# A change to a kernel

A Trainium2 kernel in raw Bass. Each change is traced through the code before it is run; then its result is given, and at the end why.

## The inputs

The reference program's inputs, by name, type and shape:

~~~text
x: float32 [6250, 96]
src: int32 [200000]
dst: int32 [200000]
edge_attr_32: float32 [200000, 32]
L0_gnn_W: float32 [96, 96]
L0_gnn_att_src: float32 [4, 24]
L0_gnn_att_dst: float32 [4, 24]
L0_gnn_gat_bias: float32 [96]
L0_gnn_proj_W: float32 [96, 96]
L0_gnn_proj_b: float32 [96]
L0_gnn_ln_g: float32 [96]
L0_gnn_ln_b: float32 [96]
L1_gnn_W1_msg: float32 [96, 96]
L1_gnn_W1_edge: float32 [32, 96]
L1_gnn_W1_root: float32 [96, 96]
L1_gnn_b1: float32 [96]
L1_gnn_W2_msg: float32 [96, 96]
L1_gnn_W2_edge: float32 [32, 96]
L1_gnn_W2_root: float32 [96, 96]
L1_gnn_b2: float32 [96]
L2_gnn_W1_l: float32 [96, 96]
L2_gnn_b1: float32 [96]
L2_gnn_W1_r: float32 [96, 96]
L2_gnn_W2_l: float32 [96, 96]
L2_gnn_b2: float32 [96]
L2_gnn_W2_r: float32 [96, 96]
L3_gnn_W1: float32 [96, 96]
L3_gnn_b1: float32 [96]
L3_gnn_W2: float32 [96, 96]
L3_gnn_b2: float32 [96]
L3_gnn_W3: float32 [96, 96]
L3_gnn_b3: float32 [96]
~~~

## The kernel

This version passes the check below. Parts that the changes do not touch are left out, as marked.

~~~python
from contextlib import ExitStack
import concourse.bass as bass
from concourse import mybir
P = 128
NODES = 6250
EDGES = 200000
DIM = 96
HEADS = 4
HDIM = DIM // HEADS
EDGE_DIM = 32
NB = -(-NODES // P)
NPAD = NB * P
# ... lines 13 to 15 left out
S = 8
T = -(-EDGES // (P * 2 * S)) * 2 * S
EPAD = P * T
ITERS = T // (2 * S)
SLOTS = 2 * ITERS
# ... lines 21 to 30 left out
GROUPS = NPAD // GN
BG = P // GN
TILES = EPAD // BF
# ... lines 34 to 39 stand in the diff
ROW_BYTES = 2 * CW
CH = 392
CHUNKS = STEPS // CH
TB_TILES = 7
assert HALF == CS * 2 * ITERS and CHUNKS * CH == STEPS and CW == CH
# ... lines 45 to 56 left out
PHASE_COLS = [W0 + HEADS, DIM] + [2 * DIM] * 4 + [DIM] * 3
# ... lines 58 to 62 left out
RING = 4
LAPS = SLOTS // RING
assert LAPS * RING == SLOTS
K9 = S + 1
AD_FIRST = 14 * S
COLUMNS_SLOT = 12
PIECES_FROM = 4
SPLIT_BITS, SPLIT_MULT, SPLIT_SHIFT = 5, 2675, 17
assert all(((e >> SPLIT_BITS) * SPLIT_MULT) >> SPLIT_SHIFT == e // T for e in range(EPAD + 1))
def out_group_base(phase, kind):
    n = 0
    for f in range(9):
        if f == phase and kind == "rows":
            return n
        n += NG
# ... lines 78 to 81 left out
def build(nc, x, src, dst, dst_before, src_tiles, dst_tiles, edge_attr, att_W, att_src, att_dst, gat_bias, proj_WT, proj_b, ln_g, ln_b,
# ... lines 83 to 85 left out
    def sb(name, shape, dt=F32):
        return ctx.enter_context(nc.sbuf_tensor(name, shape, dt))
    def sem(name):
        return ctx.enter_context(nc.semaphore(name))
# ... lines 90 to 93 left out
    counts16 = nc.dram_tensor("counts16", ((NB + 1) * P * BG, CW), BF16, kind="Internal").ap()
    counts = nc.dram_tensor("counts", ((NB + 1) * P * BG, CW), F32, kind="Internal").ap()
# ... lines 96 to 101 left out
    psX = ctx.enter_context(nc.psum_tensor("psX", [P, 1024], F32))
    psB = ctx.enter_context(nc.psum_tensor("psB", [P, 512], F32))
    weights = psB[:, 0:HEADS * K9].rearrange("p (h k) -> p h k", h=HEADS)
    X = sb("X", [P, NB, DIM])
    CG = sb("CG", [P, 4 * S * W0 + NB * DIM])
    C = CG[:, 4 * S * W0:].rearrange("p (b w) -> p b w", w=DIM)
    TB = sb("TB", [P, NB * W0])
    TB0 = TB[:, :].rearrange("p (b w) -> p b w", w=W0)
    TBW = TB[:, 0:NB * DIM].rearrange("p (b w) -> p b w", w=DIM)
    EG = sb("EG", [P, NB * W0])
# ... lines 112 to 120 left out
    BUF = sb("BUF", [P, 6 * T])
    SRC = BUF[:, 0:T].bitcast(I32)
    reset, same = BUF[:, T:2 * T], BUF[:, 2 * T:3 * T]
    BEYOND = BUF[:, 2 * T:6 * T].bitcast(BF16).rearrange("p (s n) -> p s n", s=2)
    STAGE = BUF[:, 3 * T:3 * T + 2 * 5 * CH].rearrange("p (s a k) -> p s a k", s=2, a=5)
    EA = BUF[:, 2 * T:2 * T + 4 * P].rearrange("p (s a m) -> p s a m", s=2, a=2)
    ring0 = 2 * T + 4 * P
    RHS = BUF[:, ring0:ring0 + CS * CW].bitcast(BF16).rearrange("p (j a c) -> p j a c", j=CS, a=2)
    LO = BUF[:, ring0 + CS * CW:ring0 + CS * (CW + P)].bitcast(BF16).rearrange("p (j a c) -> p j a c", j=CS, a=2)
    ring1 = ring0 + CS * (CW + P)
# ... lines 131 to 137 stand in the diff
    RHS32 = BUF[:, 0:2 * CW].rearrange("p (a c) -> p a c", a=2)
    LO32 = BUF[:, 2 * CW:2 * CW + 2 * P].rearrange("p (a c) -> p a c", a=2)
    ACC32 = BUF[:, 2 * CW + 2 * P:3 * CW + 2 * P]
    STEP = EG[:, 0:5 * HALF].rearrange("p (a k) -> p a k", a=5)
    ADDR = EG[0:1, 5 * HALF:6 * HALF].bitcast(I32)
    ROWS0 = CG[:, 0:RING * S * W0].rearrange("p (r k w) -> p r k w", r=RING, k=S)
    ROWSW = CG[:, 0:RING * S * DIM].rearrange("p (r k w) -> p r k w", r=RING, k=S)
    G = CG[:, 0:2 * S * W0].rearrange("p (s w) -> p s w", s=2)
    H = CG[:, 2 * S * W0:4 * S * W0].rearrange("p (s w) -> p s w", s=2)
    PARTS = CG[:, 0:NB * 3 * DIM // 2].bitcast(BF16).rearrange("p (b w) -> p b w", w=3 * DIM)
# ... lines 148 to 150 left out
    iota16 = sb("iota16", [P, CH], F16)
# ... lines 152 to 155 left out
    terms = sb("terms", [P, 2, HEADS, K9])
    maxima = sb("maxima", [P, 1 + HEADS * K9])
    max9 = maxima[:, 1:].rearrange("p (h k) -> p h k", k=K9)
    EX = sb("EX", [P, 2, 2, HEADS, K9])
    reset_heads = sb("reset_heads", [P, 2, HEADS, K9])
    WR = sb("WR", [DIM + 1, 9, 2 * DIM])
    WE = sb("WE", [P, 2, 4, DIM])
# ... lines 163 to 166 left out
    XTQ = sb("XTQ", [P, 2 * GB * P])
    XT = XTQ[0:DIM + 1, 0:2 * GB * P].rearrange("k (j m) -> k j m", j=2)
    STG = sb("STG", [P, 2 * GB * DIM])
    state_cols = [STG[:, 0:SW * K9].rearrange("p (c k) -> p c k", k=K9), XTQ[:, 0:SW * K9].rearrange("p (c k) -> p c k", k=K9)]
    state_flat = [STG[:, 0:SW * K9], XTQ[:, 0:SW * K9]]
    max_cols = [STG[:, 0:DIM * K9].rearrange("p (c k) -> p c k", k=K9), XTQ[:, 0:DIM * K9].rearrange("p (c k) -> p c k", k=K9)]
# ... lines 173 to 176 left out
    reset_cols = reset_flat.rearrange("p (c k) -> p c k", k=K9)
# ... lines 178 to 181 left out
    ones = sb("ones", [P, P])
# ... lines 183 to 228 left out
    RAW_T = BUF[:, 3 * T:3 * T + TB_TILES * BF].bitcast(I32)
# ... lines 230 to 233 left out
    TILE_PARTS = C[:, :, :].rearrange("p b d -> p (b d)")[:, 0:4 * TB_TILES * BF // 2].bitcast(BF16).rearrange(
# ... lines 235 to 240 left out
    BELOW = EG[:, 2 * GB * RUN:3 * GB * RUN].rearrange("p (j r) -> p j r", j=GB)
    KEY = EG[0:NB, 3600:3600 + 2 * P].bitcast(I32).rearrange("p (a m) -> p a m", a=2)
    SHIFT = SEL16[:, 0:4 * P].bitcast(F32).rearrange("p (a m) -> p a m", a=2)
    psO = ctx.enter_context(nc.psum_tensor("psO", [P, 2048], F32))
    psA = ctx.enter_context(nc.psum_tensor("psA", [P, 512], F32))
    OUTG = psO[:, 0:GB * OUT_COLS].rearrange("p (j c) -> p j c", c=OUT_COLS)
    ETERM = psO[:, :].rearrange("p (s b c) -> p s b c", s=2, b=2)
    psM = [psA, psB, psX]
    SAME = psO[:, 0:T]
    step_sums = [psA[:, 0:CW], psB[:, 0:CW], psX[:, 512:512 + CW]]
    STEP_PS = psO[:, :].rearrange("p (a k) -> p a k", a=4)[:, :, 0:CH]
    inputs_loaded = sem("inputs_loaded")
    pads_zeroed = sem("pads_zeroed")
    consts_made = sem("consts_made")
    filled = sem("filled")
    weights_made = sem("weights_made")
# ... lines 257 to 280 left out
    ad_made = sem("ad_made")
    ad_stored = sem("ad_stored")
    ad_scattered = sem("ad_scattered")
# ... lines 284 to 290 stand in the diff
    ends8_loaded = sem("ends8_loaded")
    before_ready = sem("before_ready")
    before_used = sem("before_used")
# ... lines 294 to 303 left out
    onehot_ready = sem("onehot_ready")
    counted = sem("counted")
    acc_ready = sem("acc_ready")
    flushed = [sem(f"flushed{j}") for j in range(CS)]
# ... lines 308 to 324 left out
    eterm_used = sem("eterm_used")
    scanned = sem("scanned")
    pass_begun = sem("pass_begun")
    resets_ready = sem("resets_ready")
    scales_made = sem("scales_made")
    scales_ready = sem("scales_ready")
# ... lines 331 to 337 stand in the diff
    normed = sem("normed")
    sqrt_in = sem("sqrt_in")
    sqrt_done = sem("sqrt_done")
# ... lines 341 to 343 left out
    dve_step = sem("dve_step")
# ... lines 345 to 362 left out
    input_loads += [(WE[c * EDGE_DIM:(c + 1) * EDGE_DIM, m, c, :], w) for m, w in enumerate((m1_edge, m2_edge)) for c in range(4)]
# ... lines 364 to 371 left out
    def load_blocks(eng, name, n, exact16):
        half = slice(0, BLOCK // 2) if name == "sp" else slice(BLOCK // 2, BLOCK)
        def load(i, j):
            B = n * NB + j
# ... lines 376 to 389 left out
    def _(pool):
# ... lines 391 to 407 left out
        def gather_slot(u, tab, rows_in):
            for k in range(S):
                pool.indirect_dma_start(
                    out=rows_in[:, u % RING, k, :], out_offset=None, in_=tab,
                    in_offset=bass.IndirectOffsetOnAxis(ap=SRC[:, u * S + k:u * S + k + 1], axis=0)).then_inc(
# ... lines 413 to 444 left out
        for q in range(GATHER_PASSES):
# ... lines 446 to 450 left out
            for r in range(RING):
                pool.wait_ge(hist_stored[r], 16 * LAPS * (q + 1))
# ... lines 453 to 455 left out
            if q in MAX_PASSES:
                for j in range(CS):
                    pool.wait_ge(flushed[j], 16 + 16 * (MAX_PASSES.index(q) + 1) * 2 * ITERS)
# ... lines 459 to 466 left out
    def _(sp):
# ... lines 468 to 473 left out
        sp.dma_start(ad_starts.rearrange("(p a t) h -> p a (t h)", p=P, a=HEADS),
                     H[:, :, :].rearrange("p s w -> p (s w)")[:, 0:T].unsqueeze(1).broadcast_to([P, HEADS, T])
# ... lines 476 to 484 left out
        def edge_pass(q):
            if q in MAX_PASSES:
                m = MAX_PASSES.index(q)
                if m == 0:
                    for c in range(2):
                        sp.wait_ge(stage_stored[c], 32)
# ... lines 491 to 497 stand in the diff
                sp.dma_start(ADDR, step_rows[:, m * HALF:(m + 1) * HALF]).then_inc(steps_loaded, 16)
                if m == 0:
                    sp.wait_ge(acc_zeroed, 1)
                    for j in range(CS):
                        sp.dma_start(counts16[TRASH + j:TRASH + j + P * BG - BG + 1:BG, :], ACC[:, j, :]).then_inc(flushed[j], 16)
                sp.wait_ge(steps_loaded, 32 * (m + 1))
# ... lines 504 to 510 stand in the diff
                if q in MAX_PASSES:
# ... lines 512 to 518 stand in the diff
        sp.dma_start(ad_nodes.rearrange("(b p) h -> p b h", p=P), ADN[:, :, :]).then_inc(ad_stored, 16)
        for a, tiles in enumerate((src_tiles, dst_tiles)):
            sp.dma_start(RAW[:, a, :].rearrange("p (b m) -> p b m", b=TB_TILES),
                         tiles.rearrange("(b p) m -> p b m", p=P)).then_inc(tiles_loaded, 16)
# ... lines 523 to 541 left out
        for j in range(CS):
            sp.wait_ge(flushed[j], 16 + 16 * 2 * 2 * ITERS)
# ... lines 544 to 546 left out
        with sp.If(flag == 1):
            for m in range(2):
                if m:
                    sp.wait_ge(again_flushed, 16 * HALF + 16)
                sp.dma_start(STEP, step_cols[:, :, m * HALF:(m + 1) * HALF]).then_inc(again_steps_loaded, 16)
                sp.dma_start(ADDR, step_rows[:, m * HALF:(m + 1) * HALF]).then_inc(again_steps_loaded, 16)
                sp.wait_ge(again_steps_loaded, 32 * (m + 1))
                with sp.Fori(0, HALF) as k:
                    sp.wait_ge(again_acc, k + (m * HALF + 1))
                    sp.sem_inc(turn["sp"], 1)
# ... lines 557 to 578 left out
    def _(pe):
        def node_phase(f):
            cols = PHASE_COLS[f]
            base = out_group_base(f, "rows")
            rowsrc = X if f in (ATT, MAX1, MEAN1, GCN1) else C if f in (PROJ, MAX2) else EGW
            bias = f in (PROJ, MAX1, MAX2, MEAN1, MEAN2)
            depth = DIM + 1 if bias else DIM
            def transpose_group(g):
# ... lines 587 to 589 left out
                elif g:
                    pe.wait_ge(xt_copied, g)
                for k in range(GB):
                    mm = pe.transpose(psX[0:DIM, k * P:(k + 1) * P], rowsrc[:, g * GB + k, :], ident[:, :])
                mm.then_inc(transposed, 1)
            def multiply_group(g):
                pe.wait_ge(xt_copied, f * NG + g + 1)
                pe.wait_ge(out_used, g + (base + 1))
                for k in range(GB):
                    mm = pe.matmul(OUTG[:, k, 0:cols], XT[0:depth, g % 2, k * P:(k + 1) * P], WR[0:depth, f, 0:cols],
                                   start=True, stop=f != PROJ)
                    if f == PROJ:
                        mm = pe.matmul(OUTG[:, k, 0:cols], ident[:, :], X[:, g * GB + k, :], start=False, stop=True)
                mm.then_inc(out_ready, 1)
# ... lines 604 to 615 left out
        def edge_terms(q):
            m = MAX_PASSES.index(q)
            pe.wait_ge(out_used, out_group_base({1: MAX1, 2: MAX2}[q], "carry") + 1)
            for u in range(SLOTS):
# ... lines 620 to 637 stand in the diff
                sums = psM[B % 3]
                pe.wait_ge(sums_used, i * 3 + (B + 1))
                pe.sem_inc(turn["pe"], 1)
                pe.wait_ge(block_loaded[B % 3], i * 32 + 32 * (B // 3 + 1))
                pe.sem_inc(turn["pe"], 1)
                if not exact16:
                    pe.matmul(sums[:, 0:3 * DIM], ident[:, :], NOUGHT, start=True, stop=False, skip_group_check=True)
                for b in range(NB):
                    if first and b % GB == 0:
                        pe.wait_ge(parts_made, n * NG + b // GB + 1)
                    if exact16:
                        mm = pe.matmul(sums[:, 0:3 * DIM], CNT16[:, B % 3, b:b + NB * (P - 1) + 1:NB], PARTS[:, b, :],
                                       start=b == 0, stop=b == NB - 1, skip_group_check=True)
                    else:
                        mm = pe.matmul(sums[:, 0:DIM], CNT[:, b:b + NB * (P - 1) + 1:NB], TBW[:, b, :],
                                       start=False, stop=b == NB - 1, skip_group_check=True)
                mm.then_inc(sums_ready, 1)
# ... lines 655 to 660 left out
        def count_and_sum_again():
            for m in range(2):
                with pe.Fori(0, HALF) as k:
                    pe.wait_ge(again_hot, k * 4 + 4 * (m * HALF + 1))
                    pe.sem_inc(turn["pe"], 1)
                    pe.matmul(psA[:, 0:CW], LO[:, 0, 0, :], RHS[:, 0, 0, :], start=True, stop=False)
                    pe.matmul(psA[:, 0:CW], LO[:, 0, 1, :], RHS[:, 0, 1, :], start=False, stop=True).then_inc(again_counted, 1)
            pe.wait_ge(again_acc, STEPS)
            with pe.Fori(0, NB) as b:
# ... lines 670 to 674 left out
                for h in range(NB):
                    mm = pe.matmul(psA[:, 0:DIM], CNT[:, h:h + NB * (P - 1) + 1:NB], TBW[:, h, :],
                                   start=False, stop=h == NB - 1, skip_group_check=True)
                mm.then_inc(again_used, 1)
        small = [0]
        def carries(f, q):
# ... lines 681 to 684 left out
            if q == 0:
                pe.transpose(psA[0:SW, 0:P], F0[:, 0:SW], ident[:, :])
                pe.transpose(psA[0:SW, P:2 * P], F0[:, W0:W0 + SW], ident[:, :]).then_inc(small_done, 1)
                wait_small()
                pe.transpose(psB[:, 0:SW], QT[:, 2, :], ident[0:SW, 0:SW])
                pe.transpose(psB[:, P:P + SW], QT[:, 0, :], ident[0:SW, 0:SW]).then_inc(small_done, 1)
            else:
                pe.transpose(psA[0:DIM, 0:P], ROWSW[:, RING - 1, S - 1, :], ident[:, :]).then_inc(small_done, 1)
                wait_small()
                pe.transpose(psB[:, 0:DIM], QT[0:DIM, 0, :], ident[0:DIM, 0:DIM]).then_inc(small_done, 1)
# ... lines 695 to 697 left out
            with pe.Fori(0, NG) as g:
                pe.wait_ge(out_used, g + (base + 1))
                pe.sem_inc(turn["pe"], 1)
                for j in range(GB):
                    for a in range(3):
                        mm = pe.matmul(OUTG[:, j, 0:width], SEL16[:, bass.ds(g * (GB * P) + j * P, P)],
                                       Q_PARTS[:, a, 0:width], start=a == 0, stop=a == 2)
                mm.then_inc(out_ready, 1)
        def step_columns():
            hots = 0
            for c in range(CHUNKS):
# ... lines 709 to 715 left out
                for n, b in enumerate(blocks):
                    hots += 1
                    pe.wait_ge(hot_ready, hots)
                    hot = TILE_HOT[:, n, :]
                    for h in range(2):
# ... lines 721 to 723 left out
                        mm = pe.matmul(STEP_PS[:, 2 + h, :], TILE_PARTS[:, 3, b, h, :], hot,
                                       start=b == blocks[0], stop=b == blocks[-1])
                    mm.then_inc(hot_used, 1)
# ... lines 727 to 729 left out
        def add_sample(j, last):
            for b in range(NB):
                mm = pe.matmul(psA[:, b:b + 1], BEYOND[:, j, b * P:(b + 1) * P], ones_b[:, 0:1], start=False, stop=last,
                               skip_group_check=True)
            mm.then_inc(beyond_added, 1)
# ... lines 735 to 748 left out
        pe.matmul(psB[:, 0:NB], SHIFT[:, 1, :], start_next[:, 1:NB + 1], start=False, stop=True).then_inc(small_done, 1)
        small[0] += 1
        pe.wait_ge(small_ready, small[0])
        pe.matmul(psA[0:W0, 0:P], ones[:, 0:W0], wdiag[:, :], start=True, stop=True).then_inc(small_done, 1)
        small[0] += 1
        pe.wait_ge(small_ready, small[0])
        for b in range(NB):
            mm = pe.matmul(psB[:, b:b + 1], SEL16[:, b * P:(b + 1) * P], ones_b[:, 0:1], start=True, stop=True)
        mm.then_inc(small_done, 1)
# ... lines 758 to 760 left out
        for f in (MAX1, MAX2, MEAN1, MEAN2, GCN1, GCN2, GCN3):
# ... lines 762 to 766 left out
            else:
                n = q - GATHER_PASSES
                if n == 0:
# ... lines 770 to 772 left out
                    pe.transpose(psO[0:1, 0:P], most_all[:, :], ident[:, :]).then_inc(small_done, 1)
# ... lines 774 to 784 left out
    def _(act):
        def rows_transposed(f, g):
# ... lines 787 to 789 left out
            if f == PROJ:
                nc.scalar.activation(XT[0:DIM, g % 2, :], psX[0:DIM, 0:GB * P], ACT.Identity,
                                     bias=gbT[:, 0:1]).then_inc(xt_copied, 1)
            else:
                nc.scalar.copy(XT[0:DIM, g % 2, :], psX[0:DIM, 0:GB * P]).then_inc(xt_copied, 1)
        def root_rows(f, g):
            act.wait_ge(table_made, PASS_OF_PHASE[f] * NG + g + 1)
            nc.scalar.copy(R[:, g * GB:(g + 1) * GB, :], OUTG[:, :, DIM:2 * DIM]).then_inc(out_used, 1)
        def node_phase(f, first=0):
# ... lines 799 to 804 left out
        def attention_pass():
            stored_rows = hist0.rearrange("(p t) w -> p t w", p=P)
            def head_resets(u):
                nc.scalar.copy(reset_heads[:, u % 2, :, 1:K9],
                               reset[:, u * S:(u + 1) * S].unsqueeze(1).broadcast_to([P, HEADS, S])).then_inc(resets_ready, 1)
            def rows_back(u):
                nc.scalar.copy(ROWS0[:, u % RING, :, 0:SW],
                               state_cols[u % 2][:, :, 1:K9].rearrange("p c k -> p k c")).then_inc(block_done[u % RING], 1)
            def store(u):
                act.wait_ge(block_done[u % RING], u // RING + 1)
                act.dma_start(stored_rows[:, u * S:(u + 1) * S, :], ROWS0[:, u % RING, :, :]).then_inc(hist_stored[u % RING], 16)
# ... lines 816 to 819 left out
            for u in range(SLOTS):
                if u:
                    act.wait_ge(scanned, u)
# ... lines 823 to 825 left out
                if u + 2 < SLOTS:
                    head_resets(u + 2)
                act.wait_ge(scales_made, u + 1)
                nc.scalar.copy(scales[:, :, 1:K9].rearrange("p (h w) k -> p h w k", w=HW),
                               EX[:, u % 2, 0, :, 1:K9].unsqueeze(2).broadcast_to([P, HEADS, HW, S])).then_inc(scales_ready, 1)
# ... lines 831 to 842 left out
            act.wait_ge(scanned, SLOTS)
            rows_back(SLOTS - 1)
            store(SLOTS - 1)
# ... lines 846 to 853 stand in the diff
            def store(u):
                act.wait_ge(block_done[u % RING], q * LAPS + u // RING + 1)
                act.dma_start(stored_rows[:, u * S:(u + 1) * S, :], ROWSW[:, u % RING, :, :]).then_inc(hist_stored[u % RING], 16)
            act.wait_ge(out_ready, out_group_base(f, "rows") + NG)
# ... lines 858 to 885 stand in the diff
        exps = [2 * ITERS]
        def exp(ap):
            exps[0] += 1
# ... lines 889 to 895 left out
        def deviations(blocks):
            roots[0] += 1
            act.wait_ge(sqrt_in, roots[0])
            nc.scalar.activation(stat[:, 1, blocks], stat[:, 1, blocks], ACT.Sqrt, bias=eps[:, 0:1],
                                 scale=1.0 / DIM).then_inc(sqrt_done, 1)
        def normalise(V, g, done):
            for b in range(g * GB, (g + 1) * GB):
                last = nc.scalar.activation(V[:, b, :], V[:, b, :], ACT.Identity, bias=stat[:, 0, b:b + 1], scale=stat[:, 1, b:b + 1])
            last.then_inc(done, 1)
# ... lines 905 to 918 left out
        nc.scalar.copy(SAME, same).then_inc(same_copied, 1)
# ... lines 920 to 922 left out
        def projected_rows(g):
            act.wait_ge(out_ready, out_group_base(PROJ, "rows") + g + 1)
            nc.scalar.copy(C[:, g * GB:(g + 1) * GB, :], OUTG[:, :, 0:DIM]).then_inc(out_used, 1)
# ... lines 926 to 949 left out
        for f in (MAX1, MAX2, MEAN1, MEAN2, GCN1, GCN2, GCN3):
# ... lines 951 to 964 left out
            else:
                n = PASS_OF_PHASE[f] - GATHER_PASSES
                if n == 0:
                    act.wait_ge(end_free, GATHER_PASSES)
                    for j in range(CS):
                        act.wait_ge(flushed[j], 16 + 16 * 2 * 2 * ITERS)
# ... lines 971 to 981 left out
    def _(dve):
        steps = [0, 0]
        def link(ins, behind=0):
            steps[0] += 1
            ins.then_inc(dve_step, 1)
            dve.wait_ge(dve_step, steps[1] + (steps[0] - behind))
# ... lines 988 to 991 left out
        tt = nc.vector.tensor_tensor
        ts = nc.vector.tensor_scalar
        stt = nc.vector.scalar_tensor_tensor
        nc.vector.memset(X[96:P, NB - 1, :], 0.0).then_inc(pads_zeroed, 1)
        nc.vector.memset(WE[:, :, :, :], 0.0).then_inc(pads_zeroed, 1)
# ... lines 997 to 1002 left out
        for j in range(SAMPLES):
            if j >= 2:
                dve.wait_ge(beyond_added, j - 1)
            ts(BEYOND[:, j % 2, :], NODE_IOTA, samples[:, j:j + 1], None, ALU.is_gt).then_inc(beyond_ready, 1)
# ... lines 1007 to 1010 left out
        link(ts(run_f[:, :], psA[:, 0:NB], -1.0, 0.0, ALU.add, ALU.max))
# ... lines 1012 to 1015 left out
        link(nc.vector.memset(ones[:, :], 1.0))
# ... lines 1017 to 1031 left out
        for a in range(2):
            link(tt(attp[:, a, :].rearrange("k (h w) -> k h w", w=HDIM),
                    WR[0:DIM, ATT, 0:SW].rearrange("k (h w) -> k h w", w=HW)[:, :, 0:HDIM],
                    attv[:, a, :].rearrange("k (h w) -> k h w", w=HDIM), ALU.mult))
            link(nc.vector.reduce_sum(WR[0:DIM, ATT, SW + a * HEADS:SW + (a + 1) * HEADS],
                                      attp[:, a, :].rearrange("k (h w) -> k h w", w=HDIM), AX.X))
        dve.sem_inc(weights_made, 1)
        dve.sem_inc(out_used, 1)
# ... lines 1040 to 1047 stand in the diff
            rest = EGW[:, here, :]
            link(nc.vector.tensor_copy(PARTS[:, here, 0:DIM], TBW[:, here, :]))
            link(tt(rest, TBW[:, here, :], PARTS[:, here, 0:DIM], ALU.subtract))
# ... lines 1051 to 1053 left out
        def squares(blocks):
            link(tt(mean_m2[:, blocks, :], halves[:, blocks, 1:3], halves[:, blocks, 4:6], ALU.add))
            link(tt(stat[:, 0, blocks], halves[:, blocks, 1], halves[:, blocks, 4], ALU.subtract))
            link(tt(stat[:, 0, blocks], stat[:, 0, blocks], stat[:, 0, blocks], ALU.mult))
            link(stt(stat[:, 1, blocks], stat[:, 0, blocks], DIM / 4.0, mean_m2[:, blocks, 1], ALU.mult, ALU.add))
            dve.sem_inc(sqrt_in, 1)
        def scales_of(blocks):
# ... lines 1061 to 1063 left out
            link(stt(stat[:, 0, blocks], mean_m2[:, blocks, 0], -0.5, stat[:, 1, blocks], ALU.mult, ALU.mult))
            dve.sem_inc(scales_known, 1)
        def take_rows(f, g):
            here = slice(g * GB, (g + 1) * GB)
            dve.wait_ge(out_ready, g + (out_group_base(f, "rows") + 1))
            if f in PASS_OF_PHASE:
                if f in (GCN1, GCN2, GCN3):
                    tt(TBW[:, here, :], OUTG[:, :, 0:DIM], dis[:, here].unsqueeze(2).broadcast_to([P, GB, DIM]),
                       ALU.mult).then_inc(table_made, 1)
                else:
                    ts(TBW[:, here, :], OUTG[:, :, 0:DIM], 1.0, None, ALU.mult).then_inc(table_made, 1)
# ... lines 1075 to 1090 left out
        for g in range(NG):
# ... lines 1092 to 1095 left out
            ts(ADN[:, here, :], OUTG[:, :, W0:W0 + HEADS], 1.0, None, ALU.mult).then_inc(out_used, 1)
# ... lines 1097 to 1125 left out
        def groups_before(c):
# ... lines 1127 to 1129 left out
            for col in range(GB):
                ts(BEFORE[:, col, :], iota16[:, :], tile_ends[:, c, col:col + 1], None, ALU.is_ge).then_inc(before_ready, 1)
        hots = [0]
        def pick_tiles(c):
# ... lines 1134 to 1136 left out
            for n, b in enumerate(tile_blocks(c)):
                ts(TILE_HOT[:, n, :], TK, node_f[:, b:b + 1], None, ALU.is_equal).then_inc(hot_ready, 1)
                hots[0] += 1
        def take_columns(c):
            group = group_of_steps(c)
            dve.wait_ge(hot_used, hots[0])
            if c >= 2:
                dve.wait_ge(stage_stored[c % 2], 16)
            for h in range(2):
                stt(STAGE[:, c % 2, h, :], group, -float(CW), STEP_PS[:, h, :], ALU.mult, ALU.add).then_inc(cols_taken, 1)
# ... lines 1147 to 1247 left out
        def step(ins):
            steps[0] += 1
            ins.then_inc(dve_step, 1)
        def attention_pass():
            def logits(u):
# ... lines 1253 to 1255 left out
                dve.wait_ge(gathered[r], 16 * S * (u // RING + 1))
                link(tt(z.rearrange("p h k -> p k h"), ROWS0[:, r, :, SW:W0], AD[:, here, :], ALU.add))
                step(stt(z, z, 0.2, z, ALU.mult, ALU.max))
                dve.wait_ge(resets_ready, u + 1)
                dve.wait_ge(dve_step, steps[0])
# ... lines 1261 to 1265 left out
                tt(EX[:, b, :, :, :].rearrange("p a h k -> p a (h k)"), terms[:, :, :, :].rearrange("p a h k -> p a (h k)"),
                   maxima[:, 1:].unsqueeze(1).broadcast_to([P, 2, HEADS * K9]), ALU.subtract).then_inc(exp_in, 1)
# ... lines 1268 to 1270 left out
            def states(u):
                r, b = u % RING, u % 2
                if u >= 2:
                    dve.wait_ge(block_done[(u - 2) % RING], (u - 2) // RING + 1)
                dve.wait_ge(exp_done, u + 1)
                step(tt(state_cols[b][:, :, 1:K9].rearrange("p (h w) k -> p h w k", w=HW),
                        ROWS0[:, r, :, 0:SW].rearrange("p k (h w) -> p h w k", w=HW),
                        weights[:, :, 1:K9].unsqueeze(2).broadcast_to([P, HEADS, HW, S]), ALU.mult))
                if u:
                    dve.wait_ge(scanned, u)
                step(nc.vector.tensor_copy(state_cols[b][:, :, 0:1], state_cols[1 - b][:, :, S:K9]))
                dve.wait_ge(scales_ready, u + 1)
                dve.wait_ge(dve_step, steps[0])
                nc.vector.tensor_tensor_scan(out=state_flat[b], data0=scales_flat, data1=state_flat[b], initial=0.0,
                                             op0=ALU.mult, op1=ALU.add).then_inc(scanned, 1)
            link(nc.vector.memset(scales[:, :, 0:1], 0.0))
            link(nc.vector.memset(state_cols[1][:, :, S:K9], 0.0))
            dve.sem_inc(pass_begun, 1)
            logits(0)
            for u in range(SLOTS):
                if u + 1 < SLOTS:
# ... lines 1292 to 1296 left out
                elif 0 <= piece < 2 * TABLE_ITERS + NG:
                    add_offset(piece - 2 * TABLE_ITERS)
        def running_pass(q):
            m = MAX_PASSES.index(q)
            dve.sem_inc(steps_wanted, 1)
            if m == 0:
                for c in range(2):
                    dve.wait_ge(stage_stored[c], 32)
                nc.vector.memset(ACC, 0.0).then_inc(acc_zeroed, 1)
            link(nc.vector.memset(reset_cols[:, :, 0:1], -BIG))
# ... lines 1307 to 1344 stand in the diff
                    columns = max_flat[b][:, c * half:(c + 1) * half]
# ... lines 1346 to 1358 stand in the diff
            link(tt(Q_REST[:, 0:w], Q[:, 0:w], Q_PARTS[:, 0, 0:w], ALU.subtract))
            link(nc.vector.tensor_copy(Q_PARTS[:, 1, 0:w], Q_REST[:, 0:w]))
            link(tt(Q_PARTS[:, 2, 0:w], Q_REST[:, 0:w], Q_PARTS[:, 1, 0:w], ALU.subtract))
        def carries(f, q):
            base = out_group_base(f, "carry")
            if q == 0:
                dve.wait_ge(scanned, SLOTS)
                link(nc.vector.tensor_copy(F0[:, 0:SW].unsqueeze(2), state_cols[1][:, :, S:K9]))
                link(nc.vector.tensor_copy(F0[:, W0:W0 + SW].rearrange("p (h w) -> p h w", w=HW),
                                           max9[:, :, S:K9].broadcast_to([P, HEADS, HW])))
                dve.wait_ge(block_done[RING - 1], LAPS)
                small_sent()
                small_got()
                link(nc.vector.tensor_tensor_scan(out=QT[:, 0, :], data0=wneg[0:SW, :], data1=psA[0:SW, P:2 * P],
# ... lines 1373 to 1376 left out
                link(tt(QT[:, 3, :], psA[0:SW, P:2 * P], QT[:, 0, :], ALU.subtract))
                dve.sem_inc(exp_in, 2)
                dve.wait_ge(exp_done, 2 * ITERS + 2)
                link(tt(QT[:, 3, :], QT[:, 3, :], psA[0:SW, 0:P], ALU.mult))
                link(nc.vector.tensor_tensor_scan(out=QT[:, 2, :], data0=QT[:, 1, :], data1=QT[:, 3, :],
                                                  initial=0.0, op0=ALU.mult, op1=ALU.add))
                small_sent()
                small_got()
                link(nc.vector.tensor_copy(Q[:, 0:SW], psB[:, 0:SW]))
                link(nc.vector.tensor_copy(Q[:, SW:W0], psB[:, P:P + SW:HW]))
# ... lines 1387 to 1412 left out
        def finish_maxima(f, q, g):
# ... lines 1414 to 1422 left out
            else:
# ... lines 1424 to 1427 left out
                dve.wait_ge(dve_step, steps[0])
# ... lines 1429 to 1444 left out
        def sum_by_counts(f, n):
            def see_block(j):
                B = n * NB + j
# ... lines 1448 to 1450 left out
            def take_block(j):
                B = n * NB + j
# ... lines 1453 to 1477 left out
            if n == 0:
# ... lines 1479 to 1485 left out
                with dve.If(flag == 1):
                    nc.vector.memset(ACC32, 0.0).then_inc(again_step, 1)
                    dve.wait_ge(again_step, 1)
                    for m in range(2):
                        dve.wait_ge(again_steps_loaded, 32 * (m + 1))
                        with dve.Fori(0, HALF) as k:
                            dve.wait_ge(again_flushed, k * 16 + 16 * (m * HALF + 1))
                            dve.sem_inc(turn["dve"], 1)
                            column = bass.ds(k, 1)
                            for a in range(2):
                                ts(RHS[:, 0, a, :], iota16[:, :], STEP[:, a, column], None, ALU.is_equal).then_inc(again_hot, 1)
                                ts(LO[:, 0, a, :], iota16[:, 0:P], STEP[:, 2 + a, column], None, ALU.is_equal).then_inc(again_hot, 1)
                            dve.wait_ge(again_counted, k + (m * HALF + 1))
                            dve.sem_inc(turn["dve"], 1)
                            stt(ACC32, ACC32, STEP[:, 4, column], psA[:, 0:CW], ALU.mult, ALU.add).then_inc(again_acc, 1)
# ... lines 1501 to 1503 left out
                    with dve.Fori(0, NB) as b:
# ... lines 1505 to 1508 left out
                        sum_of_parts(psA, part.rearrange("p a w -> p (a w)")).then_inc(again_step, 1)
# ... lines 1510 to 1527 left out
        for r in range(RING):
            dve.wait_ge(hist_stored[r], 16 * LAPS)
# ... lines 1530 to 1532 left out
        for g in range(NG):
# ... lines 1534 to 1542 left out
            dve.wait_ge(exp_done, 2 * ITERS + 3 + g)
# ... lines 1544 to 1556 left out
        dve.wait_ge(dve_step, steps[0])
        squares(slice(0, NB))
        scales_of(slice(0, NB))
        for g in range(NG):
# ... lines 1561 to 1566 left out
            dve.wait_ge(dve_step, steps[0])
# ... lines 1568 to 1633 left out
~~~

## The check

Each version is built for the chip and then run in the instruction-level simulator with its race detector on. The run must end, and the outputs must be finite and agree with the reference within bounds. A version can fail by a data race, a semaphore race, a deadlock, NaN or inf, wrong values, a read of memory that it has not written, or a refusal by the build. The simulator fills memory that was never written with NaN and refuses most reads of bytes that still belong to an earlier tile.

## Change 1, to the kernel above

~~~diff
--- before.py
+++ after.py
@@ -34,6 +34,7 @@
 STEPS = TILES + GROUPS
 CS = 4
 HALF = STEPS // 2
+PAIRS = HALF // 2
 CW = GN * NB
 BLOCK = BG * CW
 TRASH = NB * P * BG
@@ -131,7 +132,8 @@
     ACC = BUF[:, ring1:ring1 + CS * CW // 2].bitcast(BF16).rearrange("p (j c) -> p j c", j=CS)
     ring2 = ring1 + CS * CW // 2
     LOW = BUF[:, ring2:ring2 + 2 * CS * P].bitcast(BF16).rearrange("p (s j a c) -> p s j a c", s=2, j=CS, a=2)
-    FAR = BUF[:, ring2 + 2 * CS * P:ring2 + 3 * CS * P].bitcast(BF16).rearrange("p (j a c) -> p j a c", j=CS, a=2)
+    FAR1 = BUF[:, ring2 + 2 * CS * P:ring2 + 3 * CS * P].bitcast(BF16).rearrange("p (j a c) -> p j a c", j=CS, a=2)
+    FAR = [FAR1, LO]
     CNT16 = BUF[:, :].bitcast(BF16).rearrange("p (r c) -> p r c", r=3)
     CNT = BUF[:, 0:BLOCK]
     NOUGHT = BUF[:, BLOCK:BLOCK + 3 * DIM]
@@ -284,7 +286,7 @@
     ad_loaded = sem("ad_loaded")
     ad_first = sem("ad_first")
     same_copied = sem("same_copied")
-    low_far = sem("low_far")
+    resets_first = sem("resets_first")
     low_ready = sem("low_ready")
     gathered = [sem(f"gathered{r}") for r in range(RING)]
     tiles_loaded = sem("tiles_loaded")
@@ -331,7 +333,6 @@
     block_done = [sem(f"block_done{r}") for r in range(RING)]
     hist_stored = [sem(f"hist_stored{r}") for r in range(RING)]
     ea_loaded = [sem("ea_loaded0"), sem("ea_loaded1")]
-    eterm_ready = [sem("eterm_ready0"), sem("eterm_ready1")]
     exp_in = sem("exp_in")
     exp_done = sem("exp_done")
     scales_known = sem("scales_known")
@@ -491,7 +492,7 @@
                     sp.wait_ge(step_row_stored, 16)
                 for s in range(2):
                     if q == MAX_PASSES[1]:
-                        sp.wait_ge(eterm_ready[s], ITERS)
+                        sp.wait_ge(counted, PAIRS)
                     sp.dma_start(EA[:, s, :, :], ea[:, 2 * s:2 * s + 2, :]).then_inc(ea_loaded[s], 16)
                 sp.wait_ge(steps_wanted, m + 1)
                 sp.dma_start(STEP, step_cols[:, :, m * HALF:(m + 1) * HALF]).then_inc(steps_loaded, 16)
@@ -504,7 +505,8 @@
             def flush(u):
                 _, starts_at = nc.values_load_multi_w_load_instructions(ADDR[0:1, u * CS:(u + 1) * CS], [mybir.EngineType.SP])
                 for j in range(CS):
-                    sp.wait_ge(acc_ready, m * HALF + u * CS + j + 3)
+                    if j % 2 == 0:
+                        sp.wait_ge(acc_ready, m * PAIRS + 2 * u + j // 2 + 1)
                     sp.dma_start(bass.AP(bytes16, starts_at[j], [[BG * ROW_BYTES, P], [1, ROW_BYTES]]),
                                  ACC[:, j, :].bitcast(U8)).then_inc(flushed[j], 16)
             for u in range(SLOTS):
@@ -512,7 +514,7 @@
                     flush(u)
                 if q in MAX_PASSES and u + 2 < SLOTS:
                     s = u % 2
-                    sp.wait_ge(eterm_ready[s], u // 2 + m * ITERS + 1)
+                    sp.wait_ge(counted, m * PAIRS + 2 * u + 1)
                     sp.dma_start(EA[:, s, :, :], ea[:, 2 * (u + 2):2 * (u + 3), :]).then_inc(ea_loaded[s], 16)
         store_table(0)
         sp.wait_ge(ad_made, 1)
@@ -620,18 +622,17 @@
                 s = u % 2
                 pe.wait_ge(ea_loaded[s], 16 * (m * ITERS + u // 2 + 1))
                 for a in range(2):
-                    mm = pe.matmul(ETERM[:, s, a, 0:4 * DIM], EA[:, s, a, :], WE[:, m, :, :].rearrange("k c d -> k (c d)"),
-                                   start=True, stop=True)
-                mm.then_inc(eterm_ready[s], 1)
-                for j in range(CS):
-                    k = m * HALF + u * CS + j
-                    sums = step_sums[k % 3]
-                    if j == 0:
-                        pe.wait_ge(low_ready, m * SLOTS + u + 1)
-                    pe.wait_ge(onehot_ready, k + 1)
-                    pe.matmul(sums, LOW[:, s, j, 0, :], RHS[:, j, 0, :], start=True, stop=False)
-                    pe.matmul(sums, LOW[:, s, j, 1, :], RHS[:, j, 1, :], start=False, stop=True).then_inc(counted, 1)
-            pe.wait_ge(acc_ready, (m + 1) * HALF + 2)
+                    pe.matmul(ETERM[:, s, a, 0:4 * DIM], EA[:, s, a, :], WE[:, m, :, :].rearrange("k c d -> k (c d)"),
+                              start=True, stop=True)
+                pe.wait_ge(low_ready, m * (SLOTS + 1) + u + 2)
+                for h in range(2):
+                    pe.wait_ge(onehot_ready, m * PAIRS + 2 * u + h + 1)
+                    for j in (2 * h, 2 * h + 1):
+                        sums = step_sums[(m * HALF + u * CS + j) % 3]
+                        pe.matmul(sums, LOW[:, s, j, 0, :], RHS[:, j, 0, :], start=True, stop=False)
+                        mm = pe.matmul(sums, LOW[:, s, j, 1, :], RHS[:, j, 1, :], start=False, stop=True)
+                    mm.then_inc(counted, 1)
+            pe.wait_ge(acc_ready, (m + 1) * PAIRS)
         def sum_by_counts(n, exact16):
             def sum_block(i, j, first):
                 B = n * NB + j
@@ -846,8 +847,8 @@
         def running_pass(f, q):
             stored_rows = hist.rearrange("(p t) w -> p t w", p=P)
             def column_resets(u):
-                nc.scalar.copy(reset_cols[:, :, 1:K9],
-                               reset[:, u * S:(u + 1) * S].unsqueeze(1).broadcast_to([P, DIM // 2, S])).then_inc(resets_ready, 1)
+                return nc.scalar.copy(reset_cols[:, :, 1:K9],
+                                      reset[:, u * S:(u + 1) * S].unsqueeze(1).broadcast_to([P, DIM // 2, S]))
             def rows_back(u):
                 nc.scalar.copy(ROWSW[:, u % RING, :, :],
                                max_cols[u % 2][:, :, 1:K9].rearrange("p c k -> p k c")).then_inc(block_done[u % RING], 1)
@@ -858,28 +859,35 @@
             act.wait_ge(pass_begun, q + 1)
             m = MAX_PASSES.index(q)
             act.wait_ge(steps_loaded, 32 * (m + 1))
-            def low_one_hots(u):
-                if u >= 2:
-                    act.wait_ge(counted, m * HALF + (u - 1) * CS + 1)
-                if u or m:
-                    act.wait_ge(low_ready, m * SLOTS + u)
+            hots = m * (SLOTS + 1)
+            def low_squares(u):
                 for j in range(CS):
                     for a in range(2):
-                        far = nc.scalar.activation(FAR[:, j, a, :], iota16[:, 0:P], ACT.Square,
+                        far = nc.scalar.activation(FAR[u % 2][:, j, a, :], iota16[:, 0:P], ACT.Square,
                                                    bias=STEP[:, 2 + a, u * CS + j:u * CS + j + 1], scale=-1.0)
-                far.then_inc(low_far, 1)
-                act.wait_ge(low_far, m * SLOTS + u + 1)
-                nc.scalar.activation(LOW[:, u % 2, :, :, :], FAR, ACT.Relu, bias=ones[:, 0:1], scale=-1.0).then_inc(low_ready, 1)
+                far.then_inc(low_ready, 1)
+            def low_one_hots(u):
+                act.wait_ge(low_ready, hots + u + 1)
+                if u >= 2:
+                    act.wait_ge(counted, m * PAIRS + 2 * (u - 1))
+                return nc.scalar.activation(LOW[:, u % 2, :, :, :], FAR[u % 2], ACT.Relu, bias=ones[:, 0:1], scale=-1.0)
+            low_squares(0)
             low_one_hots(0)
+            low_squares(1)
             for u in range(SLOTS):
                 if u:
                     act.wait_ge(scanned, q * SLOTS + u)
-                column_resets(u)
-                if u:
+                if u == 0:
+                    column_resets(0).then_inc(resets_first, 1)
+                else:
+                    column_resets(u)
                     rows_back(u - 1)
                     store(u - 1)
-                if u + 1 < SLOTS:
+                if u + 2 < SLOTS:
                     low_one_hots(u + 1)
+                    low_squares(u + 2)
+                elif u + 1 < SLOTS:
+                    low_one_hots(u + 1).then_inc(low_ready, 1)
             act.wait_ge(scanned, (q + 1) * SLOTS)
             rows_back(SLOTS - 1)
             store(SLOTS - 1)
@@ -1040,8 +1048,6 @@
         dve.sem_inc(block_seen, 3)
         dve.sem_inc(sums_used, 3)
         dve.sem_inc(sums_ready, 3)
-        dve.sem_inc(counted, 1)
-        dve.sem_inc(acc_ready, 2)
         dve.sem_inc(again_used, 1)
         dve.sem_inc(again_flushed, 16)
         def split(here, g):
@@ -1307,38 +1313,47 @@
             link(nc.vector.memset(max_cols[1][:, :, S:K9], 0.0))
             dve.sem_inc(pass_begun, 1)
             dve.wait_ge(steps_loaded, 32 * (m + 1))
-            def one_hots(n):
-                j, k = n % CS, m * HALF + n - 2
-                if n >= 2:
-                    dve.wait_ge(acc_ready, k + 2)
-                ts(RHS[:, j, 0, :], iota16[:, :], STEP[:, 0, n:n + 1], None, ALU.is_equal)
-                if n >= 2:
-                    dve.wait_ge(counted, k + 2)
-                ts(RHS[:, j, 1, :], iota16[:, :], STEP[:, 1, n:n + 1], None, ALU.is_equal).then_inc(onehot_ready, 1)
+            def one_hot(n, a):
+                return ts(RHS[:, n % CS, a, :], iota16[:, :], STEP[:, a, n:n + 1], None, ALU.is_equal)
             def accumulate(n):
-                j, k = n % CS, m * HALF + n
-                dve.wait_ge(flushed[j], 16 * (k // CS + 1))
-                stt(ACC[:, j, :], ACC[:, (j - 1) % CS, :], STEP[:, 4, n:n + 1], step_sums[k % 3], ALU.mult, ALU.add).then_inc(acc_ready, 1)
+                j = n % CS
+                return stt(ACC[:, j, :], ACC[:, (j - 1) % CS, :], STEP[:, 4, n:n + 1], step_sums[(m * HALF + n) % 3], ALU.mult, ALU.add)
+            def flushed_before(n):
+                dve.wait_ge(flushed[n % CS], 16 * ((m * HALF + n) // CS + 1))
+            def pair(p):
+                n, done = 2 * p, m * PAIRS + p
+                if p and done > 1:
+                    dve.wait_ge(acc_ready, done - 1)
+                one_hot(n, 0)
+                one_hot(n, 1)
+                if p:
+                    flushed_before(n - 2)
+                one_hot(n + 1, 0)
+                if p:
+                    dve.wait_ge(counted, done)
+                    accumulate(n - 2)
+                    flushed_before(n - 1)
+                one_hot(n + 1, 1).then_inc(onehot_ready, 1)
+                if p:
+                    dve.wait_ge(onehot_ready, done + 1)
+                    accumulate(n - 1).then_inc(acc_ready, 1)
             for u in range(SLOTS):
-                i, s = u // 2, u % 2
                 r, b = u % RING, u % 2
-                for j in range(CS):
-                    one_hots(u * CS + j)
-                    if u * CS + j >= 2:
-                        accumulate(u * CS + j - 2)
-                    if j == 0:
-                        if u:
-                            dve.wait_ge(scanned, q * SLOTS + u)
-                        step(nc.vector.tensor_copy(max_cols[b][:, :, 0:1], max_cols[1 - b][:, :, S:K9]))
+                pair(2 * u)
+                if u:
+                    dve.wait_ge(scanned, q * SLOTS + u)
+                nc.vector.tensor_copy(max_cols[b][:, :, 0:1], max_cols[1 - b][:, :, S:K9])
+                pair(2 * u + 1)
                 if u >= 2:
                     dve.wait_ge(block_done[(u - 2) % RING], q * LAPS + (u - 2) // RING + 1)
-                dve.wait_ge(dve_step, steps[0])
-                dve.wait_ge(resets_ready, q * SLOTS + u + 1)
-                dve.wait_ge(eterm_ready[s], m * ITERS + i + 1)
                 dve.wait_ge(gathered[r], 16 * S * (q * LAPS + u // RING + 1))
                 tt(max_cols[b][:, :, 1:K9].rearrange("p c (a k) -> p c a k", a=2),
                    ROWSW[:, r, :, :].rearrange("p (a k) c -> p c a k", a=2),
-                   ETERM[:, s, :, 0:4 * DIM].rearrange("p a (k c) -> p c a k", c=DIM), ALU.add).then_inc(eterm_used, 1)
+                   ETERM[:, u % 2, :, 0:4 * DIM].rearrange("p a (k c) -> p c a k", c=DIM), ALU.add).then_inc(eterm_used, 1)
+                if u:
+                    dve.wait_ge(block_done[(u - 1) % RING], q * LAPS + (u - 1) // RING + 1)
+                else:
+                    dve.wait_ge(resets_first, m + 1)
                 dve.wait_ge(eterm_used, m * SLOTS + u + 1)
                 half = DIM // 2 * K9
                 for c in range(2):
@@ -1346,13 +1361,14 @@
                     scan = nc.vector.tensor_tensor_scan(out=columns, data0=reset_flat, data1=columns, initial=0.0,
                                                         op0=ALU.add, op1=ALU.max)
                 scan.then_inc(scanned, 1)
-            for n in range(HALF - 2, HALF):
-                dve.wait_ge(acc_ready, m * HALF + n + 2)
-                dve.wait_ge(counted, m * HALF + n + 2)
-                accumulate(n)
+            dve.wait_ge(counted, (m + 1) * PAIRS)
+            dve.wait_ge(acc_ready, (m + 1) * PAIRS - 1)
+            flushed_before(HALF - 2)
+            link(accumulate(HALF - 2))
+            flushed_before(HALF - 1)
+            accumulate(HALF - 1).then_inc(acc_ready, 1)
             dve.wait_ge(scanned, (q + 1) * SLOTS)
             dve.wait_ge(block_done[RING - 1], (q + 1) * LAPS)
-            dve.wait_ge(counted, (m + 1) * HALF + 1)
             dve.sem_inc(end_free, 1)
         def split_carries(w):
             link(nc.vector.tensor_copy(Q_PARTS[:, 0, 0:w], Q[:, 0:w]))
~~~

### Trace

1. Hunks in order.
- `PAIRS = HALF // 2`. T = 98·16 = 1568, ITERS = 98, SLOTS = 196, HALF = 784, PAIRS = 392, two pairs per slot.
- `FAR = [FAR1, LO]`: odd slots use LO's bytes, no growth.
- Semaphores: `low_far` and `eterm_ready` go, `resets_first` comes.
- SP: EA reloads wait on `counted`; `flush` waits on `acc_ready` once per pair.
- PE: no increment on the ETERM matmuls; new `low_ready` value; `onehot_ready` and `counted` per pair; banks `step_sums[k % 3]`.
- ACT: squares run a slot ahead; `low_ready` comes from the squares; `column_resets` signals only at u = 0.
- DVE: seeds of `counted` and `acc_ready` removed; `pair(p)` replaces the per-step loop; waits on `dve_step`, `resets_ready`, `eterm_ready` dropped.

2. Do the counts meet? At m = 0: pair(0) raises `onehot_ready` to 1, PE h = 0 raises `counted` to 1. pair(1) has done = 1, skips the `acc_ready` wait, raises `onehot_ready` to 2, and `accumulate(1)` raises `acc_ready` to 1. So pair p leaves `acc_ready` at m·392 + p. pair(391) leaves 391, the tail waits 391 and makes 392, which PE's final wait asks for. For m = 1, pair(1) has done = 393 and waits 392, already there. `low_ready` per pass: squares 0..195 plus the final Relu give 197 = SLOTS + 1. PE at u = 195 waits m·197 + 197, met by that Relu. The totals agree.

3. Flush against accumulate. `flush(u)` j = 0, 1 waits `2u + 1`, given by `accumulate(4u+1)` in pair 2u+1; j = 2, 3 waits `2u + 2`, given by `accumulate(4u+3)`. The even accumulate has no increment and is covered by the later DVE increment, the VectorE queue being strict FIFO by the Trainium skill's PSUM page. `flushed_before(n)` precedes each accumulate with the old value. For n = 4 it needs flush(0) j = 0, which needs `acc_ready` 1 from pair(1): no cycle.

4. Does `step_sums` rotate safely with two steps per signal? PE pair p writes banks (2p)%3 and (2p+1)%3. Pair 1 writes steps 2, 3: banks 2 and 0, psX[512:] and psA. Step 0 also lives in psA and is read by `accumulate(0)`, which now stands before `one_hot(3, 1).then_inc(onehot_ready, 1)`. PE waits for 2, raised by that later DVE instruction. Meanwhile `accumulate(1)` reads psB, which pair 1 does not write. Pair 2 writes banks 1, 2: step 4 reuses step 1's psB, read in pair(1), and step 5 reuses step 2's bank, read by `accumulate(2)` before the increment to 3. In general the running `accumulate(2p−1)` holds the third bank: at p = 391 PE writes banks 2, 0 and step 781 sits in bank 1. For m = 1 the offset 784 % 3 = 1 shifts all alike. No two engines meet in a bank.

5. Same-engine chain on ACC. `accumulate(n-2)` reads ACC written by `accumulate(n-3)` of pair p−1, whose increment makes p. The wait in pair p is `acc_ready, done - 1`, so the value needs running. Pair p runs `accumulate(2p−1)` and leaves p; pair p needs `accumulate(2p−3)` from pair p−1, which left p−1 = done − 1. The wait is exact. `accumulate(n-1)` reads the result of `accumulate(n-2)` after `wait_ge(onehot_ready, done + 1)`, an increment on the instruction after the writer. At m = 0, p = 1, `accumulate(0)` reads ACC[:, 3] after `flushed[0]` ≥ 16, whose DMA followed `acc_zeroed`. The tail links 782 to 783.

6. RHS overwrite. Pair p writes slots (2p)%4 and (2p+1)%4, last read by PE pair p−2. Pair p−1 waited `counted` ≥ done − 1, which includes PE pair p−2 (its increment makes p−1). Across passes the tail waits `counted` 392.

7. ETERM without `eterm_ready`. DVE's `tt` for slot u follows pair(2u+1), which waits `counted` ≥ m·392 + 2u + 1. That increment sits on PE's h = 0 matmul of slot u, issued after the ETERM matmuls. The Trainium skill's TensorE page states that matmuls end in program order. The same value gates SP's reload of `EA[:, s]`. The wait on `eterm_used` before PE rewrites ETERM is not among the printed lines of `edge_terms`, apart from the loop head; whether it lies in a left-out line is not visible. The printed chain: PE slot u+2 ETERM matmuls follow PE's wait `onehot_ready` ≥ 2(u+1)+2 in slot u+1, raised in pair(2u+3), after DVE waited `eterm_used` u+1. That orders it regardless.

8. LOW and FAR on ACT. PE slot u waits `u + 2`, raised by squares(u+1), issued after Relu(u). Relu(u) waits `hots + u + 1`, squares(u)'s own increment, closing the read of FAR. LOW[u%2] is rewritten after `counted` ≥ 2(u−1), both halves of slot u−2. Squares(u+2) overwrite FAR[u%2], read by Relu(u); Relu(u+1)'s wait on squares(u+1), issued after Relu(u), lies between. At the start of m = 1, squares(0) follow `pass_begun`. LO is otherwise used only in the `flag == 1` branch, after both passes; RHS, LO, ACC, LOW, FAR1 are disjoint. LO's shape (4, 2, 128) bf16 equals FAR1's. Earlier users of those bytes (BEYOND, STAGE, RAW_T) end before `steps_loaded`, the same gate FAR1 has.

9. Cycle check at u = 0: ACT issues squares(0), Relu(0), squares(1) without outside waits, `low_ready` = 2, PE proceeds. At ACT iteration u, Relu(u+1) needs `counted` ≥ 2u, which needs pair(2u−1), long issued. PE slot u+1 needs squares(u+2) from ACT iteration u, which needs `scanned` u; DVE's scan u−1 needs `block_done` from ACT iteration u−1. Nothing waits backward.

10. reset_cols. `column_resets(u)` follows `scanned` ≥ q·196 + u, so scan u−1 has read. Scan u waits `block_done[(u-1)%4]`, raised by `rows_back(u - 1)`, issued right after `column_resets(u)`. At u = 0 `resets_first` m+1 serves. `resets_ready` is still raised and awaited in the attention pass only; no printed later wait uses it.

11. The carry copy into `max_cols[b][:, :, 0:1]` lost its `step`. Its reader, the scan, waits `eterm_used` raised by the later `tt`. Its source comes after `scanned`. Column 0 is not read by `rows_back`, which takes 1:K9. `steps[0]` is not advanced and `dve_step` not raised, so they stay equal. The removed final `counted` wait is replaced by the tail's.

12. Can a wait be met by another increment? `low_ready` comes from ACT only, `counted` from PE only, `acc_ready` and `onehot_ready` from DVE only, each in one order.

13. Weighing. No deadlock, count mismatch or bank clash follows. Many orders now rest on an increment carried by a later instruction of the same in-order engine. The riskiest access is PE's write of step 2p+1 into the bank that `accumulate(n - 2)` reads, closed by `one_hot(n + 1, 1).then_inc(onehot_ready, 1)` standing after it. The forecast is a pass.

Verdict before the run: it passes the check (chance of passing: 77 in 100).

### Result

The version passed the check. It also gave the right result on a Trainium2 chip.

## Why change 1 passed

A near version failed with a data race:

~~~text
PsumBankConflict: PSUM bank conflict (core 0): PE WRITE(psO) and the earlier DVE READ(psO) both use PSUM bank 4, partitions 0-31, and nothing orders them: the earlier instruction is DVE instruction #2482 and engine PE is only synchronized with DVE instructions through #2480.
Prior Instruction I-49306 : DVE TensorTensor wait:S[gathered0]>=6400 out=[dt.float32@STG_set+1:[[1344, 128], [9, 96], [1, 8]]] in=[dt.float32@CG_set:[[8032, 128], [1, 96], [96, 8]], dt.float32@psO_set:[[2048, 128], [1, 96], [96, 8]]] op=AluOpType.add  update:S[eterm_used]++1
[cut]
~~~

From that version to this one (the hunks that bear on the fault; one other is left out):

~~~diff
--- before.py
+++ after.py
@@ -71,6 +71,4 @@
 SPLIT_BITS, SPLIT_MULT, SPLIT_SHIFT = 5, 2675, 17
 assert all(((e >> SPLIT_BITS) * SPLIT_MULT) >> SPLIT_SHIFT == e // T for e in range(EPAD + 1))
-EDGE_PIECES = (((0, 0, 4 * DIM), (1, 0, 512 - 4 * DIM), (1, 512 - 4 * DIM, 8 * DIM - 512)),
-               ((0, 0, 1024 - 8 * DIM), (0, 1024 - 8 * DIM, 12 * DIM - 1024), (1, 0, 4 * DIM)))
 def out_group_base(phase, kind):
     n = 0
@@ -249,8 +247,8 @@
     psA = ctx.enter_context(nc.psum_tensor("psA", [P, 512], F32))
     OUTG = psO[:, 0:GB * OUT_COLS].rearrange("p (j c) -> p j c", c=OUT_COLS)
-    ETERM = psO[:, 0:2 * S * DIM].rearrange("p (s k c) -> p s k c", s=2, k=S)
+    ETERM = psO[:, :].rearrange("p (s b c) -> p s b c", s=2, b=2)
     psM = [psA, psB, psX]
     SAME = psO[:, 0:T]
-    step_sums = [psA[:, 0:CW], psB[:, 0:CW], psX[:, 512:512 + CW], psO[:, 1536:1536 + CW]]
+    step_sums = [psA[:, 0:CW], psB[:, 0:CW], psX[:, 512:512 + CW]]
     STEP_PS = psO[:, :].rearrange("p (a k) -> p a k", a=4)[:, :, 0:CH]
     inputs_loaded = sem("inputs_loaded")
@@ -624,14 +622,14 @@
                 s = u % 2
                 pe.wait_ge(ea_loaded[s], 16 * (m * ITERS + u // 2 + 1))
-                for a, first, cols in EDGE_PIECES[s]:
-                    at = (2 * s + a) * 4 * DIM + first
-                    pe.matmul(psO[:, at:at + cols], EA[:, s, a, :],
-                              WE[:, m, :, :].rearrange("k c d -> k (c d)")[:, first:first + cols], start=True, stop=True)
+                for a in range(2):
+                    pe.matmul(ETERM[:, s, a, 0:4 * DIM], EA[:, s, a, :], WE[:, m, :, :].rearrange("k c d -> k (c d)"),
+                              start=True, stop=True)
                 pe.wait_ge(low_ready, m * (SLOTS + 1) + u + 2)
                 for h in range(2):
                     pe.wait_ge(onehot_ready, m * PAIRS + 2 * u + h + 1)
                     for j in (2 * h, 2 * h + 1):
-                        pe.matmul(step_sums[j], LOW[:, s, j, 0, :], RHS[:, j, 0, :], start=True, stop=False)
-                        mm = pe.matmul(step_sums[j], LOW[:, s, j, 1, :], RHS[:, j, 1, :], start=False, stop=True)
+                        sums = step_sums[(m * HALF + u * CS + j) % 3]
+                        pe.matmul(sums, LOW[:, s, j, 0, :], RHS[:, j, 0, :], start=True, stop=False)
+                        mm = pe.matmul(sums, LOW[:, s, j, 1, :], RHS[:, j, 1, :], start=False, stop=True)
                     mm.then_inc(counted, 1)
             pe.wait_ge(acc_ready, (m + 1) * PAIRS)
@@ -1350,6 +1348,7 @@
                     dve.wait_ge(block_done[(u - 2) % RING], q * LAPS + (u - 2) // RING + 1)
                 dve.wait_ge(gathered[r], 16 * S * (q * LAPS + u // RING + 1))
-                tt(max_cols[b][:, :, 1:K9], ROWSW[:, r, :, :].rearrange("p k c -> p c k"),
-                   ETERM[:, u % 2, :, :].rearrange("p k c -> p c k"), ALU.add).then_inc(eterm_used, 1)
+                tt(max_cols[b][:, :, 1:K9].rearrange("p c (a k) -> p c a k", a=2),
+                   ROWSW[:, r, :, :].rearrange("p (a k) c -> p c a k", a=2),
+                   ETERM[:, u % 2, :, 0:4 * DIM].rearrange("p a (k c) -> p c a k", c=DIM), ALU.add).then_inc(eterm_used, 1)
                 if u:
                     dve.wait_ge(block_done[(u - 1) % RING], q * LAPS + (u - 1) // RING + 1)
~~~

The exposed place is the edge-term buffer. PE starts slot u+1's `ETERM` matmuls once `onehot_ready` has reached 2u+2 (first max pass), raised in `pair(2 * u + 1)`, before DVE's `tt` reads slot u. No wait orders the two. Only the layout keeps them apart: `ETERM = psO[:, :].rearrange("p (s b c) -> p s b c", s=2, b=2)` gives each slot two 512-column banks of its own. A slot's banks are rewritten at u+2, after `onehot_ready` increments that follow DVE's wait on `eterm_used`.

The rule is on the Trainium skill's PSUM page: two engines in one bank × quadrant collide even at disjoint columns, so the guard goes by bank.

The near version packed slot 0 into columns 0–767 and slot 1 into 768–1535 and put a fourth `step_sums` entry at column 1536. Columns 512–1023 then held both slots. The message's reader waits `gathered0>=6400` = 128·50, which is q = 1, u = 0, and reads 96·8 = 768 columns. The writer is likely slot 1's piece `(0, 0, 1024 - 8 * DIM)` at columns 768–1023, and bank 4 likely `psO`'s second bank. PE is synchronized through #2480, likely the `onehot_ready` increment, with `accumulate(1)` between it and the read, #2482. No chip run of that version is shown.

The trace in hindsight. The forecast was right. Steps 4 and 7 carried it: the three-bank rotation and the reuse of an `ETERM` slot at u+2. No step tested slot u+1's write against slot u's read, the overlap that broke the near version.

Step 5: "whose increment makes p" is false; `accumulate(n-3)` leaves p−1, as the step itself then found. Step 7: "whether it lies in a left-out line is not visible" is false; `edge_terms` is printed whole and has no `eterm_used` wait.

Step 8 (other uses of `LO`, `RAW_T`) and step 10 (later waits on `resets_ready`) rested on left-out lines. The simulator pass shows no race or deadlock from them on the paths that ran.

To carry over. Where PE writes one half of a double-buffered PSUM tensor while DVE reads the other with no wait between them, work out each half's columns against the 512-column fp32 banks: the halves must share no bank, since disjoint columns are not enough.
